# A change to a kernel

A Trainium2 kernel in Tile for eight cores. Each change is traced through the code before it is run; then its result is given, and at the end why.

## The kernel

This version passes the check below. Lines that stand in the diff are not repeated here, as marked.

~~~python
import contextlib
import concourse.bass as bass
import concourse.tile as tile
from concourse import mybir
DT = mybir.dt
F32, BF16, FP16 = DT.float32, DT.bfloat16, DT.float16
ALU = mybir.AluOpType
AF = mybir.ActivationFunctionType
AX = mybir.AxisListType
MESH = ("core_a", "core_b", "hbm")
# ... lines 11 to 18 stand in the diff
CAUSAL = -1e9
SCALE = HD ** -0.5
GROUPS = [list(range(8))]
def input_shard_spec():
    return {
        "x": (MESH, None, None),
        "ctx_1024": (MESH, None, None),
        "L0_ffn_w_gate": (MESH, None),
        "L0_ffn_w_up": (MESH, None),
        "L0_ffn_w_down": (None, MESH),
    }
def kernel(tc, ins, outs):
    nc = tc.nc
    out = outs[0]
    V, S, G, PE = nc.vector, nc.scalar, nc.gpsimd, nc.tensor
    with contextlib.ExitStack() as es:
        cp = es.enter_context(tc.sbuf_pool(name="const", bufs=1))
        wp = es.enter_context(tc.sbuf_pool(name="work", bufs=2))
        sp = es.enter_context(tc.sbuf_pool(name="small", bufs=4))
        ps_a = es.enter_context(tc.psum_pool(name="ps_a", bufs=2))
        ps_b = es.enter_context(tc.psum_pool(name="ps_b", bufs=2))
        ps_d = es.enter_context(tc.psum_pool(name="ps_d", bufs=2))
        ps_o = es.enter_context(tc.psum_pool(name="ps_o", bufs=1))
        ps_m = es.enter_context(tc.psum_pool(name="ps_m", bufs=1))
        pro_stack = contextlib.ExitStack()
        pro = pro_stack.enter_context(tc.sbuf_pool(name="pro", bufs=1))
        wide = [False]
        turn = [0]
        def pm(shape, dtype=F32):
            if not wide[0]:
                return ps_m.tile(shape, dtype, name="m")
            turn[0] += 1
            pool, nm = ((ps_a, "a"), (ps_b, "b"), (ps_a, "a"), (ps_b, "b"), (ps_m, "m"))[turn[0] % 5]
            return pool.tile(shape, dtype, name=nm)
# ... lines 53 to 119 stand in the diff
            mv = sp.tile([P, 2], F32, name="mv")
            V.bn_aggr(mv[:], st[:])
            rs = sp.tile([P, 2], F32, name="rs")
            V.tensor_scalar(rs[:, 0:1], mv[:, 1:2], EPS, None, ALU.add)
# ... lines 124 to 135 stand in the diff
            rs = ln_stats(x_sb[:, t])
# ... lines 137 to 142 stand in the diff
            pq = pm([P, T])
            for c in range(NC):
                PE.matmul(pq[:], wattn[:, c, b * P:(b + 1) * P], hT[:, c], start=c == 0, stop=c == NC - 1)
            raw = pro.tile([P, T], BF16, name="qraw", bufs=2)
            V.tensor_scalar(raw[:], pq[:], colf[:, b:b + 1], None, ALU.add)
            pc = ps_d.tile([P, T], F32, name="d")
            PE.matmul(pc[:], cen[:], raw[:], start=True, stop=True)
            sq = pro.tile([P, T], BF16, name="sq", bufs=2)
# ... lines 151 to 229 stand in the diff
            pp = pm([P, D])
            for c in range(NC):
# ... lines 232 to 263 stand in the diff
            h2 = wp.tile([P, D], BF16, name="h")
            G.tensor_scalar(h2[:], x1[:], rs[:, 0:1], rs[:, 1:2], ALU.mult, ALU.add)
            h2T = wp.tile([P, NC, P], BF16, name="h2T")
            transpose_tile(h2T[:], h2[:], NC)
            xq = wp.tile([P, 4, P], BF16, name="xq", bufs=3)
            pq = pm([P, 4, P])
            for b in range(4):
# ... lines 271 to 348 stand in the diff
            h3 = fp.tile([P, D], F32, name="h3")
            G.tensor_scalar(h3[:], x2[:], rs[:, 0:1], rs[:, 1:2], ALU.mult, ALU.add)
            am = sp.tile([P, 4], F32, name="am")
            V.tensor_reduce(am[:, 0:1], h3[:], AX.X, ALU.max, apply_absolute_value=True)
# ... lines 353 to 403 stand in the diff
                if step + 1 < NU:
# ... lines 405 to 415 stand in the diff
~~~

## The check

Each version is built for the chip and then run in the instruction-level simulator with its race detector on. The run must end, and the outputs must be finite and agree with the reference within bounds. A version can fail by a data race, a semaphore race, a deadlock, NaN or inf, wrong values, a read of memory that it has not written, or a refusal by the build. The simulator fills memory that was never written with NaN and refuses most reads of bytes that still belong to an earlier tile. Tile gives a tile its slot at its first write; tiles of one tag take their slots in the order in which the code first writes them, while other ready work may be reordered; a deadlock over slots is found when the kernel is built.

## Change 1, to the kernel above

~~~diff
--- before.py
+++ after.py
@@ -11,8 +11,9 @@
 P, T, D, H, HD, INNER = 128, 512, 512, 16, 32, 2048
 NT = T // P
 NC = D // P
-UH = 8
+UH = 4
 NU = NT * H // UH
+UT = H // UH
 NCH = 8
 EPS = 1e-5
 NEG = -1e30
@@ -53,67 +54,64 @@
         x_sb = cp.tile([P, NT, D], BF16, name="x_sb")
         xr = ins["x"][0].rearrange("(t p) d -> p t d", p=P)
         nc.sync.dma_start(out=x_sb[:, 0:2], in_=xr[:, 0:2])
-        nc.sync.dma_start(out=x_sb[:, 2:4], in_=xr[:, 2:4])
         wattn = pro.tile([P, NC, 3 * D], BF16, name="wattn")
         war = ins["L0_attn_W_attn"][:, :].rearrange("(c p) o -> p c o", p=P)
         for c in range(NC):
             nc.scalar.dma_start(out=wattn[:, c], in_=war[:, c])
+        nc.sync.dma_start(out=x_sb[:, 2:4], in_=xr[:, 2:4])
+        rvec = {}
+        for n, w in (("L0_attn_b_attn", 3 * D), ("L0_attn_q_gamma", HD), ("L0_attn_q_beta", HD), ("L0_attn_k_gamma", HD),
+                     ("L0_attn_k_beta", HD), ("L0_xattn_bk", D), ("L0_xattn_bv", D), ("L0_xattn_bq", D),
+                     ("L0_attn_b_proj", D), ("L0_xattn_bo", D)):
+            rvec[n] = cp.tile([1, w], BF16, name="row" + n)
+        small = list(rvec)
+        def load_rows(names):
+            for n in names:
+                nc.sync.dma_start(out=rvec[n][:], in_=ins[n][:].unsqueeze(0))
+        load_rows(small[0:5])
         ctxT = pro.tile([P, NC, T], BF16, name="ctxT")
         nc.sync.dma_start_transpose(out=ctxT[:], in_=ins["ctx_1024"][0])
         wT = {}
         for n in ("Wk", "Wv", "Wq", "Wo"):
             wT[n] = (pro if n in ("Wk", "Wv") else cp).tile([P, NC, D], BF16, name="wT" + n)
+        for n in ("Wk", "Wv"):
             nc.sync.dma_start_transpose(out=wT[n][:], in_=ins["L0_xattn_" + n][:, :])
+        load_rows(small[5:])
+        wproj = cp.tile([P, NC, D], BF16, name="wproj")
+        nc.sync.dma_start(out=wproj[:], in_=ins["L0_attn_W_proj"][:, :].rearrange("(c p) o -> p c o", p=P))
+        nc.sync.dma_start_transpose(out=wT["Wq"][:], in_=ins["L0_xattn_Wq"][:, :])
         wl = pro.tile([P, 3, 1024], BF16, name="wl")
         nc.sync.dma_start_transpose(out=wl[:, 0].rearrange("p (c o) -> p c o", c=NC), in_=ins["L0_ffn_w_gate"][:, :])
         nc.sync.dma_start_transpose(out=wl[:, 1].rearrange("p (c o) -> p c o", c=NC), in_=ins["L0_ffn_w_up"][:, :])
         nc.sync.dma_start_transpose(out=wl[:, 2].rearrange("p (c o) -> p c o", c=2), in_=ins["L0_ffn_w_down"][:, :])
-        rows = {}
-        colb = cp.tile([P, 16], BF16, name="colb")
-        gb = cp.tile([P, 4], BF16, name="gb")
-        with nc.allow_non_contiguous_dma(reason="bias columns"):
-            nc.gpsimd.dma_start(out=colb[:, 0:8], in_=ins["L0_attn_b_attn"][0:2 * D].rearrange("(c p) -> p c", p=P))
-            for j, n in enumerate(("q_gamma", "q_beta", "k_gamma", "k_beta")):
-                for r in range(4):
-                    nc.gpsimd.dma_start(out=gb[r * HD:(r + 1) * HD, j:j + 1], in_=ins["L0_attn_" + n][:].unsqueeze(1))
-            nc.gpsimd.dma_start(out=colb[:, 8:12], in_=ins["L0_xattn_bq"][:].rearrange("(c p) -> p c", p=P))
-            nc.gpsimd.dma_start(out=colb[:, 12:16], in_=ins["L0_xattn_bk"][:].rearrange("(c p) -> p c", p=P))
-        for n in ("L0_attn_b_attn", "L0_attn_b_proj", "L0_xattn_bv", "L0_xattn_bo"):
-            rows[n] = cp.tile([1, D], BF16, name="row" + n)
-            nc.scalar.dma_start(out=rows[n][:], in_=ins[n][ins[n].shape[0] - D:].unsqueeze(0))
-        wproj = cp.tile([P, NC, D], BF16, name="wproj")
-        nc.scalar.dma_start(out=wproj[:], in_=ins["L0_attn_W_proj"][:, :].rearrange("(c p) o -> p c o", p=P))
+        nc.sync.dma_start_transpose(out=wT["Wo"][:], in_=ins["L0_xattn_Wo"][:, :])
         def const(shape, dtype, name, value):
             t = cp.tile(shape, dtype, name=name)
             V.memset(t[:], value)
             return t
         neghalf = const([P, 1], F32, "neghalf", -0.5)
         eps_col = const([P, 1], F32, "eps_col", EPS)
+        magic = const([P, 1], F32, "magic", -1536.0)
         ident = const([P, P], BF16, "ident", 0.0)
         G.affine_select(out=ident[:], in_=ident[:], compare_op=ALU.not_equal, fill=1.0, base=0, pattern=[[-1, P]], channel_multiplier=1)
         cmask = const([P, P], BF16, "cmask", 0.0)
         G.affine_select(out=cmask[:], in_=cmask[:], compare_op=ALU.is_ge, fill=CAUSAL, base=0, pattern=[[-1, P]], channel_multiplier=1)
+        hmask = const([P, 4], F32, "hmask", 1.0)
+        G.affine_select(out=hmask[:], in_=hmask[:], compare_op=ALU.is_ge, fill=0.0, base=0, pattern=[[-HD, 4]], channel_multiplier=1)
+        G.affine_select(out=hmask[:], in_=hmask[:], compare_op=ALU.is_ge, fill=0.0, base=HD - 1, pattern=[[HD, 4]], channel_multiplier=-1)
         ones_row = const([1, P], BF16, "ones_row", 1.0)
         ones_bf = const([P, P], BF16, "ones_bf", 1.0)
         ones_f = const([P, P], F32, "ones_f", 1.0)
-        hmask = const([P, 4], F32, "hmask", 1.0)
-        G.affine_select(out=hmask[:], in_=hmask[:], compare_op=ALU.is_ge, fill=0.0, base=0, pattern=[[-HD, 4]], channel_multiplier=1)
-        G.affine_select(out=hmask[:], in_=hmask[:], compare_op=ALU.is_ge, fill=0.0, base=HD - 1, pattern=[[HD, 4]], channel_multiplier=-1)
         blk = const([P, P], BF16, "blk", 1.0 / HD)
         V.tensor_tensor(blk[:].rearrange("p (a b) -> p a b", a=4), blk[:].rearrange("p (a b) -> p a b", a=4),
                         hmask[:].unsqueeze(2).to_broadcast([P, 4, HD]), ALU.mult)
         cen = cp.tile([P, P], BF16, name="cen")
         V.tensor_tensor(cen[:], ident[:], blk[:], ALU.subtract)
+        ident16 = cp.tile([P, P], FP16, name="ident16")
+        V.tensor_copy(ident16[:], ident[:])
         tgt = cp.tile([P, UH, 8], F32, name="tgt")
         for j in range(8):
-            V.memset(tgt[:, :, j:j + 1], float(2 * (31 - j) - T))
-        colf = cp.tile([P, 16], F32, name="colf")
-        V.tensor_copy(colf[:], colb[:])
-        gbf = cp.tile([P, 4], F32, name="gbf")
-        V.tensor_copy(gbf[:], gb[:])
-        V.tensor_scalar(gbf[:, 0:2], gbf[:, 0:2], SCALE, None, ALU.mult)
-        bqs = cp.tile([P, 4], F32, name="bqs")
-        V.tensor_scalar(bqs[:], colf[:, 8:12], SCALE, None, ALU.mult)
+            V.memset(tgt[:, :, j:j + 1], float(2 * (31 - j) - T - 1))
         def ln_stats(src):
             st = sp.tile([P, 6], F32, name="st")
             V.bn_stats(st[:], src)
@@ -124,12 +122,18 @@
             G.tensor_tensor(rs[:, 0:1], rs[:, 0:1], neghalf[:], ALU.pow)
             V.tensor_scalar(rs[:, 1:2], mv[:, 0:1], rs[:, 0:1], -1.0, ALU.mult, ALU.mult)
             return rs
-        def transpose_tile(dst, src, n, copy=None):
+        def transpose_tile(dst, src, n):
             for a in range(0, n, 4):
                 pt = pm([P, 4, P], BF16)
                 for c in range(4):
                     PE.transpose(pt[:, c], src[:, (a + c) * P:(a + c + 1) * P], ident[:])
-                (copy or S.copy)(dst[:, a:a + 4], pt[:])
+                S.copy(dst[:, a:a + 4], pt[:])
+        def transpose_q(dst, src, n):
+            for a in range(0, n, 4):
+                pt = pm([P, 4, P], FP16)
+                for c in range(4):
+                    PE.transpose(pt[:, c], src[:, (a + c) * P:(a + c + 1) * P], ident16[:])
+                S.activation(dst[:, a:a + 4], pt[:], AF.Identity, bias=magic[:])
         wide[0] = True
         hT = pro.tile([P, NC, T], BF16, name="hT")
         for t in range(NT):
@@ -137,6 +141,22 @@
             h = wp.tile([P, D], BF16, name="h")
             S.activation(h[:], x_sb[:, t], AF.Identity, bias=rs[:, 1:2], scale=rs[:, 0:1])
             transpose_tile(hT[:, :, t * P:(t + 1) * P], h[:], NC)
+        pc0 = ps_d.tile([P, 20], F32, name="d")
+        def column(j, row):
+            PE.matmul(pc0[:, j:j + 1], row, ones_row[0:1, 0:1], start=True, stop=True)
+        for j in range(8):
+            column(j, rvec["L0_attn_b_attn"][:, j * P:(j + 1) * P])
+        for j, n in enumerate(("q_gamma", "q_beta", "k_gamma", "k_beta")):
+            rep = cp.tile([1, 4, HD], BF16, name="rep" + n)
+            V.tensor_copy(rep[:], rvec["L0_attn_" + n][:].unsqueeze(1).to_broadcast([1, 4, HD]))
+            column(8 + j, rep[:].rearrange("p a b -> p (a b)"))
+        for j in range(4):
+            column(12 + j, rvec["L0_xattn_bk"][:, j * P:(j + 1) * P])
+            column(16 + j, rvec["L0_xattn_bq"][:, j * P:(j + 1) * P])
+        colf = cp.tile([P, 20], F32, name="colf")
+        V.tensor_copy(colf[:], pc0[:])
+        V.tensor_scalar(colf[:, 8:10], colf[:, 8:10], SCALE, None, ALU.mult)
+        V.tensor_scalar(colf[:, 16:20], colf[:, 16:20], SCALE, None, ALU.mult)
         qT = cp.tile([P, 4, T], BF16, name="qT")
         kpad = cp.tile([P, H, T], BF16, name="kpad")
         for b in (0, 4, 1, 5, 2, 6, 3, 7):
@@ -151,79 +171,76 @@
             S.activation(sq[:], pc[:], AF.Square)
             pv = pm([P, T])
             PE.matmul(pv[:], blk[:], sq[:], start=True, stop=True)
-            lnv = pro.tile([P, T], F32, name="lnv", bufs=2)
-            S.activation(lnv[:], pv[:], AF.Ln, bias=eps_col[:])
-            S.activation(lnv[:], lnv[:], AF.Exp, scale=-0.5)
-            j = 0 if b < 4 else 2
+            rstd = pro.tile([P, T], F32, name="rstd", bufs=2)
+            S.activation(rstd[:], pv[:], AF.Abs_reciprocal_sqrt, bias=eps_col[:])
+            j = 8 if b < 4 else 10
             qn = pro.tile([P, T], BF16, name="qn", bufs=2)
-            V.scalar_tensor_tensor(qn[:], pc[:], gbf[:, j:j + 1], lnv[:], ALU.mult, ALU.mult)
+            V.scalar_tensor_tensor(qn[:], pc[:], colf[:, j:j + 1], rstd[:], ALU.mult, ALU.mult)
             if b < 4:
-                V.tensor_scalar(qT[:, b], qn[:], gbf[:, j + 1:j + 2], None, ALU.add)
+                V.tensor_scalar(qT[:, b], qn[:], colf[:, j + 1:j + 2], None, ALU.add)
             else:
-                V.tensor_scalar(qn[:], qn[:], gbf[:, j + 1:j + 2], None, ALU.add)
                 for r in range(4):
-                    G.tensor_scalar(kpad[:, (b - 4) * 4 + r], qn[:], hmask[:, r:r + 1], 1.0, ALU.mult, ALU.mult)
+                    G.tensor_scalar(kpad[:, (b - 4) * 4 + r], qn[:], colf[:, j + 1:j + 2], hmask[:, r:r + 1], ALU.add, ALU.mult)
         vaug = cp.tile([P, NT, H, HD + 1], BF16, name="vaug")
         G.memset(vaug[:, :, :, HD:HD + 1], 1.0)
         for t in range(NT):
             pv = pm([P, D])
             for c in range(NC):
                 PE.matmul(pv[:], hT[:, c, t * P:(t + 1) * P], wattn[:, c, 2 * D:], start=c == 0, stop=False)
-            PE.matmul(pv[:], ones_row[:], rows["L0_attn_b_attn"][:], start=False, stop=True)
-            V.tensor_copy(vaug[:, t, :, 0:HD], pv[:].rearrange("p (h d) -> p h d", h=H))
+            PE.matmul(pv[:], ones_row[:], rvec["L0_attn_b_attn"][:, 2 * D:], start=False, stop=True)
+            S.copy(vaug[:, t, :, 0:HD], pv[:].rearrange("p (h d) -> p h d", h=H))
         xkpad = cp.tile([P, H, T], BF16, name="xkpad")
-        for b in range(4):
-            pk = pm([P, T])
-            for c in range(NC):
-                PE.matmul(pk[:], wT["Wk"][:, c, b * P:(b + 1) * P], ctxT[:, c], start=c == 0, stop=c == NC - 1)
-            kt = pro.tile([P, T], BF16, name="qn", bufs=2)
-            S.activation(kt[:], pk[:], AF.Identity, bias=colf[:, 12 + b:13 + b])
-            for r in range(4):
-                G.tensor_scalar(xkpad[:, b * 4 + r], kt[:], hmask[:, r:r + 1], 1.0, ALU.mult, ALU.mult)
         xvaug = cp.tile([P, NT, H, HD + 1], BF16, name="xvaug")
-        G.memset(xvaug[:, :, :, HD:HD + 1], 1.0)
-        for t in range(NT):
-            pv = pm([P, D])
-            for c in range(NC):
-                PE.matmul(pv[:], ctxT[:, c, t * P:(t + 1) * P], wT["Wv"][:, c], start=c == 0, stop=False)
-            PE.matmul(pv[:], ones_row[:], rows["L0_xattn_bv"][:], start=False, stop=True)
-            V.tensor_copy(xvaug[:, t, :, 0:HD], pv[:].rearrange("p (h d) -> p h d", h=H))
-        wscale = cp.tile([P, 8], F32, name="wscale")
+        def context_kv():
+            for b in range(4):
+                pk = pm([P, T])
+                for c in range(NC):
+                    PE.matmul(pk[:], wT["Wk"][:, c, b * P:(b + 1) * P], ctxT[:, c], start=c == 0, stop=c == NC - 1)
+                kt = pro.tile([P, T], BF16, name="kt", bufs=2)
+                S.activation(kt[:], pk[:], AF.Identity, bias=colf[:, 12 + b:13 + b])
+                for r in range(4):
+                    V.tensor_scalar(xkpad[:, b * 4 + r], kt[:], hmask[:, r:r + 1], None, ALU.mult)
+            G.memset(xvaug[:, :, :, HD:HD + 1], 1.0)
+            for t in range(NT):
+                pv = pm([P, D])
+                for c in range(NC):
+                    PE.matmul(pv[:], ctxT[:, c, t * P:(t + 1) * P], wT["Wv"][:, c], start=c == 0, stop=False)
+                PE.matmul(pv[:], ones_row[:], rvec["L0_xattn_bv"][:], start=False, stop=True)
+                S.copy(xvaug[:, t, :, 0:HD], pv[:].rearrange("p (h d) -> p h d", h=H))
+        wscale = cp.tile([P, 9], F32, name="wscale")
         wall = cp.tile([P, 8, 3, 1024], BF16, name="wall")
-        parts = cp.tile([P, 4], F32, name="wparts")
-        V.memset(parts[:], 0.0)
-        for wi in range(3):
-            junk = pro.tile([P, 1024], BF16, name="junk")
-            S.activation(junk[:], wl[:, wi], AF.Abs, accum_out=parts[:, wi:wi + 1])
-        allp = cp.tile([P, 8, 4], F32, name="allp")
-        with tc.collective(replica_groups=GROUPS, shared_outs=[allp[:]], sems=1) as cc:
-            cc.remote_dma_broadcast_einops(allp[:], parts[:], remote_sem=cc.sems[0], repeat="R p f -> S p R f")
-            cc.wait_inc(cc.sems[0], 16, acquire=[allp[:]])
-        tot = cp.tile([P, 4], F32, name="wtot")
-        V.tensor_reduce(tot[:], allp[:].rearrange("p r f -> p f r"), AX.X, ALU.add)
-        pt = pm([P, 4])
-        PE.matmul(pt[:, 0:3], ones_f[:], tot[:, 0:3], start=True, stop=True)
-        V.tensor_scalar(wscale[:, 0:3], pt[:, 0:3], 1.0 / (D * INNER), 1e-5, ALU.mult, ALU.max)
-        V.reciprocal(wscale[:, 3:6], wscale[:, 0:3])
-        wt = wl
-        for wi in range(3):
-            G.tensor_scalar(wt[:, wi], wl[:, wi], wscale[:, 3 + wi:4 + wi], 192.0, ALU.mult, ALU.add)
-            G.tensor_scalar(wt[:, wi], wt[:, wi], 193.0, 191.0, ALU.min, ALU.max)
-            G.tensor_scalar(wt[:, wi], wt[:, wi], -192.0, 1.0, ALU.add, ALU.mult)
-        with tc.collective(replica_groups=GROUPS, shared_outs=[wall[:]], sems=1) as cc:
-            cc.remote_dma_broadcast_einops(wall[:].rearrange("p r a b -> p r (a b)"), wt[:].rearrange("p a b -> p (a b)"),
-                                           remote_sem=cc.sems[0], repeat="R p f -> S p R f")
-            cc.wait_inc(cc.sems[0], 16, acquire=[wall[:]])
-        wide[0] = False
-        pro_stack.close()
-        fp = es.enter_context(tc.sbuf_pool(name="ffn", bufs=1))
-        gath = fp.tile([P, 1, 8, D], BF16, name="gath")
+        def ffn_weights():
+            parts = cp.tile([P, 4], F32, name="wparts")
+            V.memset(parts[:], 0.0)
+            for wi in range(3):
+                junk = pro.tile([P, 1024], BF16, name="junk")
+                S.activation(junk[:], wl[:, wi], AF.Abs, accum_out=parts[:, wi:wi + 1])
+            allp = cp.tile([P, 8, 4], F32, name="allp")
+            with tc.collective(replica_groups=GROUPS, shared_outs=[allp[:]], sems=1) as cc:
+                cc.remote_dma_broadcast_einops(allp[:], parts[:], remote_sem=cc.sems[0], repeat="R p f -> S p R f")
+                cc.wait_inc(cc.sems[0], 16, acquire=[allp[:]])
+            tot = cp.tile([P, 4], F32, name="wtot")
+            V.tensor_reduce(tot[:], allp[:].rearrange("p r f -> p f r"), AX.X, ALU.add)
+            pt = pm([P, 4])
+            PE.matmul(pt[:, 0:3], ones_f[:], tot[:, 0:3], start=True, stop=True)
+            V.tensor_scalar(wscale[:, 0:3], pt[:, 0:3], 1.0 / (D * INNER), 1e-5, ALU.mult, ALU.max)
+            V.tensor_scalar(wscale[:, 3:6], wscale[:, 0:3], 0.5, None, ALU.mult)
+            V.tensor_scalar(wscale[:, 6:9], wscale[:, 0:3], -0.5, None, ALU.mult)
+            for wi in range(3):
+                neg = pro.tile([P, 1024], BF16, name="junk")
+                V.tensor_scalar(neg[:], wl[:, wi], wscale[:, 6 + wi:7 + wi], None, ALU.is_lt)
+                V.scalar_tensor_tensor(wl[:, wi], wl[:, wi], wscale[:, 3 + wi:4 + wi], neg[:], ALU.is_gt, ALU.subtract)
+            with tc.collective(replica_groups=GROUPS, shared_outs=[wall[:]], sems=1) as cc:
+                cc.remote_dma_broadcast_einops(wall[:].rearrange("p r a b -> p r (a b)"), wl[:].rearrange("p a b -> p (a b)"),
+                                               remote_sem=cc.sems[0], repeat="R p f -> S p R f")
+                cc.wait_inc(cc.sems[0], 16, acquire=[wall[:]])
+        x1s, xqs, x2s, osb, selfo = {}, {}, {}, {}, {}
         outr = out.rearrange("r (t p) d -> t p r d", p=P)
-        x1s, xqs, x2s, osb = {}, {}, {}, {}
+        obank = ps_o.tile([P, 3, UH, HD + 1], F32, name="obank")
         def normalize(o, o_ps):
-            rec = sp.tile([P, 8, 1], F32, name="rec")
+            rec = sp.tile([P, UH, 1], F32, name="rec")
             V.reciprocal(rec[:], o_ps[:, :, HD:HD + 1])
-            V.tensor_tensor(o, o_ps[:, :, 0:HD], rec[:].to_broadcast([P, 8, HD]), ALU.mult)
+            V.tensor_tensor(o, o_ps[:, :, 0:HD], rec[:].to_broadcast([P, UH, HD]), ALU.mult)
         def project(o, w, brow):
             oT = wp.tile([P, NC, P], BF16, name="oT")
             transpose_tile(oT[:], o[:].rearrange("p h d -> p (h d)"), NC)
@@ -232,32 +249,33 @@
                 PE.matmul(pp[:], oT[:, c], w[:, c], start=c == 0, stop=False)
             PE.matmul(pp[:], ones_row[:], brow[:], start=False, stop=True)
             return pp
-        def phase_self(i):
+        def self_head(i, h):
             nk = i + 1
-            mx = sp.tile([P, H], F32, name="mx")
-            o = wp.tile([P, H, HD], BF16, name="o")
-            for h in range(H):
-                if h % 8 == 0:
-                    o_ps = ps_o.tile([P, 8, HD + 1], F32, name="o_ps")
-                s = ps_a.tile([P, T], F32, name="a")
-                PE.matmul(s[:, 0:nk * P], qT[:, h // 4, i * P:nk * P], kpad[:, h, 0:nk * P], start=True, stop=False)
-                PE.matmul(s[:, i * P:nk * P], ident[:], cmask[:], start=False, stop=True)
-                V.tensor_reduce(mx[:, h:h + 1], s[:, 0:nk * P], AX.X, ALU.max)
-                dg = wp.tile([P, P], BF16, name="dg", bufs=4)
-                G.tensor_scalar(dg[:], ident[:], mx[:, h:h + 1], -1.0, ALU.mult, ALU.mult)
-                st = ps_d.tile([P, 4, P], F32, name="d")
-                for j in range(nk):
-                    PE.matmul(st[:, j], kpad[:, h, j * P:(j + 1) * P], qT[:, h // 4, i * P:nk * P], start=True, stop=False)
-                    PE.matmul(st[:, j], ones_bf[:], dg[:], start=False, stop=j != i)
-                    if j == i:
-                        PE.matmul(st[:, j], cmask[:], ident[:], start=False, stop=True)
-                pT = wp.tile([P, 4, P], BF16, name="pT", bufs=2)
-                S.activation(pT[:, 0:nk], st[:, 0:nk], AF.Exp)
-                for j in range(nk):
-                    PE.matmul(o_ps[:, h % 8], pT[:, j], vaug[:, j, h], start=j == 0, stop=j == nk - 1)
-                if h % 8 == 7:
-                    normalize(o[:, h - 7:h + 1], o_ps)
-            pp = project(o, wproj, rows["L0_attn_b_proj"])
+            if h == 0:
+                selfo[i] = wp.tile([P, H, HD], BF16, name="o"), sp.tile([P, H], F32, name="mx")
+            o, mx = selfo[i]
+            if h % UH == 0:
+                selfo["ps"] = obank[:, 0]
+            s = ps_a.tile([P, T], F32, name="a")
+            PE.matmul(s[:, 0:nk * P], qT[:, h // 4, i * P:nk * P], kpad[:, h, 0:nk * P], start=True, stop=False)
+            PE.matmul(s[:, i * P:nk * P], ident[:], cmask[:], start=False, stop=True)
+            V.tensor_reduce(mx[:, h:h + 1], s[:, 0:nk * P], AX.X, ALU.max)
+            dg = wp.tile([P, P], BF16, name="dg", bufs=4)
+            G.tensor_scalar(dg[:], ident[:], mx[:, h:h + 1], -1.0, ALU.mult, ALU.mult)
+            st = ps_d.tile([P, 4, P], F32, name="d")
+            for j in range(nk):
+                PE.matmul(st[:, j], kpad[:, h, j * P:(j + 1) * P], qT[:, h // 4, i * P:nk * P], start=True, stop=False)
+                PE.matmul(st[:, j], ones_bf[:], dg[:], start=False, stop=j != i)
+                if j == i:
+                    PE.matmul(st[:, j], cmask[:], ident[:], start=False, stop=True)
+            pT = wp.tile([P, 4, P], BF16, name="pT", bufs=3)
+            S.activation(pT[:, 0:nk], st[:, 0:nk], AF.Exp)
+            for j in range(nk):
+                PE.matmul(selfo["ps"][:, h % UH], pT[:, j], vaug[:, j, h], start=j == 0, stop=j == nk - 1)
+            if h % UH == UH - 1:
+                normalize(o[:, h - UH + 1:h + 1], selfo["ps"])
+        def self_out(i):
+            pp = project(selfo[i][0], wproj, rvec["L0_attn_b_proj"])
             x1 = wp.tile([P, D], F32, name="x1", bufs=4)
             V.tensor_tensor(x1[:], pp[:], x_sb[:, i], ALU.add)
             rs = ln_stats(x1[:])
@@ -271,78 +289,71 @@
                 for c in range(NC):
                     PE.matmul(pq[:, b], wT["Wq"][:, c, b * P:(b + 1) * P], h2T[:, c], start=c == 0, stop=c == NC - 1)
             for b in range(4):
-                S.activation(xq[:, b], pq[:, b], AF.Identity, bias=bqs[:, b:b + 1], scale=SCALE)
+                S.activation(xq[:, b], pq[:, b], AF.Identity, bias=colf[:, 16 + b:17 + b], scale=SCALE)
             x1s[i], xqs[i] = x1, xq
-        piv, mneg, cnts, y8s, thr, ops = {}, {}, {}, {}, {}, {}
-        cands = {}
+        negs, y8s, thr, ops, cands, tops = {}, {}, {}, {}, {}, {}
+        cnts = cp.tile([P, NU, UH], F32, name="cnts")
         def scores(pool, nm, u, k):
-            h = (u % 2) * UH + k
+            h = (u % UT) * UH + k
             s = pool.tile([P, T], F32, name=nm)
-            PE.matmul(s[:], xqs[u // 2][:, h // 4], xkpad[:, h], start=True, stop=True)
+            PE.matmul(s[:], xqs[u // UT][:, h // 4], xkpad[:, h], start=True, stop=True, skip_group_check=True)
             return s
         def cand(u, k):
             if k == 0:
                 cands[u] = wp.tile([P, UH, NCH, 8], F32, name="cands")
+                tops[u] = wp.tile([P, UH, 3, 8], F32, name="tops")
             s = scores(ps_a, "a", u, k)
             for c in range(NCH):
                 V.max(cands[u][:, k, c], s[:, c * (T // NCH):(c + 1) * (T // NCH)])
-        def pivot(u):
-            t24 = wp.tile([P, UH, 3, 8], F32, name="t24")
-            for k in range(UH):
-                src = cands[u][:, k].rearrange("p c e -> p (c e)")
-                for r in range(3):
-                    V.max(t24[:, k, r], src)
-                    if r < 2:
-                        V.match_replace(src, t24[:, k, r], src, NEG)
-            piv[u] = sp.tile([P, UH], F32, name="piv")
-            mneg[u] = sp.tile([P, UH], F32, name="mneg")
-            hi = sp.tile([P, UH], F32, name="hi")
-            u24 = t24[:, :, 2, 7]
-            V.tensor_scalar(hi[:], u24, -1.0 - 2.0 ** -20, None, ALU.mult)
-            V.scalar_tensor_tensor(piv[u][:], u24, -1.0 + 2.0 ** -20, hi[:], ALU.mult, ALU.max)
-            V.tensor_scalar(mneg[u][:], t24[:, :, 0, 0], -1.0, None, ALU.mult)
-            cnts[u] = sp.tile([P, UH], F32, name="cnt")
-            y8s[u] = wp.tile([P, UH, 8], F32, name="y8")
+            src = cands[u][:, k].rearrange("p c e -> p (c e)")
+            for r in range(3):
+                V.max(tops[u][:, k, r], src)
+                if r < 2:
+                    V.match_replace(src, tops[u][:, k, r], src, NEG)
+            if k == UH - 1:
+                negs[u] = wp.tile([P, UH, 3, 8], F32, name="negs", bufs=3)
+                V.tensor_scalar(negs[u][:], tops[u][:], -1.0, None, ALU.mult)
         def below(u, k):
-            h = (u % 2) * UH + k
-            s = ps_b.tile([P, T], F32, name="b")
-            PE.matmul(s[:], xqs[u // 2][:, h // 4], xkpad[:, h], start=True, stop=False, skip_group_check=True)
+            if k == 0:
+                y8s[u] = wp.tile([P, UH, 8], F32, name="y8")
+            s = scores(ps_b, "b", u, k)
             sg = wp.tile([P, T], BF16, name="sgn", bufs=4)
-            S.activation(sg[:], s[:], AF.Sign, bias=piv[u][:, k:k + 1], accum_out=cnts[u][:, k:k + 1])
+            S.activation(sg[:], s[:], AF.Sign, bias=negs[u][:, k, 2, 7:8], accum_out=cnts[:, u, k:k + 1])
             pen = wp.tile([P, T], BF16, name="pen", bufs=4)
             G.tensor_scalar(pen[:], sg[:], 1.0, NEG, ALU.add, ALU.mult)
             PE.matmul(s[:], ident[:], pen[:], start=False, stop=True, skip_group_check=True)
             V.max(y8s[u][:, k], s[:])
-        def threshold(u):
-            oh = wp.tile([P, UH, 8], F32, name="oh")
-            V.tensor_tensor(oh[:], cnts[u][:].unsqueeze(2).to_broadcast([P, UH, 8]), tgt[:], ALU.is_equal)
-            V.tensor_tensor(oh[:], oh[:], y8s[u][:], ALU.mult)
-            thr[u] = sp.tile([P, UH], F32, name="thr")
-            V.tensor_reduce(thr[u][:], oh[:], AX.X, ALU.add)
+            if k == UH - 1:
+                oh = wp.tile([P, UH, 8], F32, name="oh")
+                V.tensor_tensor(oh[:], cnts[:, u].unsqueeze(2).to_broadcast([P, UH, 8]), tgt[:], ALU.is_equal)
+                V.tensor_tensor(oh[:], oh[:], y8s[u][:], ALU.mult)
+                thr[u] = sp.tile([P, UH], F32, name="thr")
+                V.tensor_reduce(thr[u][:], oh[:], AX.X, ALU.add)
         def attend(u, k):
-            h = (u % 2) * UH + k
-            i = u // 2
+            h = (u % UT) * UH + k
+            i = u // UT
             if k == 0:
-                ops[u] = ps_o.tile([P, UH, HD + 1], F32, name="o_ps")
+                ops[u] = obank[:, 1 + u % 2]
                 if i not in osb:
                     osb[i] = wp.tile([P, H, HD], BF16, name="ox")
             s = scores(ps_b, "b", u, k)
             lack = wp.tile([P, T], BF16, name="sgn", bufs=4)
             S.activation(lack[:], s[:], AF.Relu, bias=thr[u][:, k:k + 1], scale=-1.0)
             pen = wp.tile([P, T], BF16, name="pen", bufs=4)
-            G.tensor_scalar(pen[:], lack[:], NEG, mneg[u][:, k:k + 1], ALU.mult, ALU.add)
+            G.tensor_scalar(pen[:], lack[:], NEG, negs[u][:, k, 0, 0:1], ALU.mult, ALU.add)
             st = ps_d.tile([P, 4, P], F32, name="d")
             for j in range(4):
                 PE.matmul(st[:, j], xkpad[:, h, j * P:(j + 1) * P], xqs[i][:, h // 4], start=True, stop=False)
                 PE.matmul(st[:, j], pen[:, j * P:(j + 1) * P], ident[:], start=False, stop=True)
-            pT = wp.tile([P, 4, P], BF16, name="pT", bufs=2)
+            pT = wp.tile([P, 4, P], BF16, name="pT", bufs=3)
             S.activation(pT[:], st[:], AF.Exp)
             for j in range(4):
                 PE.matmul(ops[u][:, k], pT[:, j], xvaug[:, j, h], start=j == 0, stop=j == 3)
             if k == UH - 1:
-                normalize(osb[i][:, h - 7:h + 1], ops[u])
-        def phase_ffn(i):
-            pp = project(osb[i], wT["Wo"], rows["L0_xattn_bo"])
+                normalize(osb[i][:, h - UH + 1:h + 1], ops[u])
+        fst = {}
+        def ffn_in(i):
+            pp = project(osb[i], wT["Wo"], rvec["L0_xattn_bo"])
             x2 = fp.tile([P, D], F32, name="x2")
             V.tensor_tensor(x2[:], pp[:], x1s[i][:], ALU.add)
             rs = ln_stats(x2[:])
@@ -353,51 +364,59 @@
             V.tensor_scalar(am[:, 0:1], am[:, 0:1], 1e-5, 1.0 / 127, ALU.max, ALU.mult)
             V.reciprocal(am[:, 1:2], am[:, 0:1])
             V.tensor_scalar(am[:, 2:3], wscale[:, 0:1], am[:, 0:1], 0.5, ALU.mult, ALU.mult)
-            V.tensor_scalar(am[:, 3:4], wscale[:, 1:2], am[:, 0:1], am[:, 2:3], ALU.mult, ALU.mult)
+            V.tensor_tensor(am[:, 3:4], wscale[:, 1:2], am[:, 0:1], ALU.mult)
             q16 = fp.tile([P, D], FP16, name="q16")
-            V.tensor_scalar(q16[:], h3[:], am[:, 1:2], 1536.0, ALU.mult, ALU.add)
-            qb = fp.tile([P, D], BF16, name="qb")
-            V.tensor_scalar(qb[:], q16[:], -1536.0, None, ALU.add)
+            G.tensor_scalar(q16[:], h3[:], am[:, 1:2], 1536.0, ALU.mult, ALU.add)
             qbT = fp.tile([P, NC, P], BF16, name="qbT")
-            transpose_tile(qbT[:], qb[:], NC)
+            transpose_q(qbT[:], q16[:], NC)
             gu = fp.tile([P, INNER], F32, name="gu")
-            for k in range(4):
-                sl = slice(k * 512, (k + 1) * 512)
-                pg = pm([P, 512])
-                for c in range(NC):
-                    PE.matmul(pg[:], qbT[:, c], wall[:, 2 * k:2 * k + 2, 0, c * 256:(c + 1) * 256], start=c == 0, stop=c == NC - 1)
-                th = fp.tile([P, 512], F32, name="th", bufs=2)
-                S.activation(th[:], pg[:], AF.Tanh, scale=am[:, 2:3])
-                sg = fp.tile([P, 512], F32, name="sg")
-                V.scalar_tensor_tensor(sg[:], th[:], 1.0, pg[:], ALU.add, ALU.mult)
-                pu = pm([P, 512])
-                for c in range(NC):
-                    PE.matmul(pu[:], qbT[:, c], wall[:, 2 * k:2 * k + 2, 1, c * 256:(c + 1) * 256], start=c == 0, stop=c == NC - 1)
-                V.scalar_tensor_tensor(gu[:, sl], pu[:], am[:, 3:4], sg[:], ALU.mult, ALU.mult)
-            am2 = sp.tile([P, 4], F32, name="am2")
+            fst[i] = x2, am, qbT, gu
+        def ffn_gate(i, k):
+            x2, am, qbT, gu = fst[i]
+            pg = pm([P, 512])
+            for c in range(NC):
+                PE.matmul(pg[:], qbT[:, c], wall[:, 2 * k:2 * k + 2, 0, c * 256:(c + 1) * 256], start=c == 0, stop=c == NC - 1)
+            th = fp.tile([P, 512], F32, name="th", bufs=2)
+            S.activation(th[:], pg[:], AF.Tanh, scale=am[:, 2:3])
+            sg = fp.tile([P, 512], F32, name="sg")
+            V.scalar_tensor_tensor(sg[:], th[:], 1.0, pg[:], ALU.add, ALU.mult)
+            pu = pm([P, 512])
+            for c in range(NC):
+                PE.matmul(pu[:], qbT[:, c], wall[:, 2 * k:2 * k + 2, 1, c * 256:(c + 1) * 256], start=c == 0, stop=c == NC - 1)
+            V.scalar_tensor_tensor(gu[:, k * 512:(k + 1) * 512], pu[:], am[:, 3:4], sg[:], ALU.mult, ALU.mult)
+        def ffn_out(i):
+            x2, am, qbT, gu = fst[i]
+            am2 = sp.tile([P, 5], F32, name="am2")
             V.tensor_reduce(am2[:, 0:1], gu[:], AX.X, ALU.max, apply_absolute_value=True)
-            V.tensor_scalar(am2[:, 0:1], am2[:, 0:1], 1e-5, 1.0 / 127, ALU.max, ALU.mult)
+            V.tensor_scalar(am2[:, 0:1], am2[:, 0:1], am[:, 2:3], 1e-5, ALU.mult, ALU.max)
+            V.tensor_scalar(am2[:, 0:1], am2[:, 0:1], 1.0 / 127, None, ALU.mult)
             V.reciprocal(am2[:, 1:2], am2[:, 0:1])
+            V.tensor_tensor(am2[:, 3:4], am2[:, 1:2], am[:, 2:3], ALU.mult)
             V.tensor_tensor(am2[:, 2:3], wscale[:, 2:3], am2[:, 0:1], ALU.mult)
             g16 = fp.tile([P, INNER], FP16, name="g16")
-            V.tensor_scalar(g16[:], gu[:], am2[:, 1:2], 1536.0, ALU.mult, ALU.add)
-            gq = fp.tile([P, INNER], BF16, name="gq")
-            V.tensor_scalar(gq[:], g16[:], -1536.0, None, ALU.add)
+            V.tensor_scalar(g16[:], gu[:], am2[:, 3:4], 1536.0, ALU.mult, ALU.add)
             gqT = fp.tile([P, 16, P], BF16, name="gqT")
-            transpose_tile(gqT[:], gq[:], 16)
+            transpose_q(gqT[:], g16[:], 16)
             pd = pm([P, D])
             for c in range(16):
                 PE.matmul(pd[:], gqT[:, c], wall[:, c // 2, 2, (c % 2) * 512:(c % 2) * 512 + 512], start=c == 0, stop=c == 15)
             x3 = wp.tile([P, D], BF16, name="x3")
             V.scalar_tensor_tensor(x3[:], pd[:], am2[:, 2:3], x2[:], ALU.mult, ALU.add)
-            with tc.collective(replica_groups=GROUPS, shared_outs=[gath[:, 0]], sems=1) as cc:
-                cc.remote_dma_broadcast_einops(gath[:, 0], x3[:], remote_sem=cc.sems[0], repeat="R p f -> S p R f")
-                cc.wait_inc(cc.sems[0], 16, acquire=[gath[:, 0]])
-            nc.sync.dma_start(out=outr[i], in_=gath[:, 0])
-        phase_self(0)
+            gath = fp.tile([P, 8, D], BF16, name="gath")
+            with tc.collective(replica_groups=GROUPS, shared_outs=[gath[:]], sems=1) as cc:
+                cc.remote_dma_broadcast_einops(gath[:], x3[:], remote_sem=cc.sems[0], repeat="R p f -> S p R f")
+                cc.wait_inc(cc.sems[0], 16, acquire=[gath[:]])
+            nc.sync.dma_start(out=outr[i], in_=gath[:])
+        for h in range(H):
+            self_head(0, h)
+        self_out(0)
+        context_kv()
+        ffn_weights()
+        wide[0] = False
+        pro_stack.close()
+        fp = es.enter_context(tc.sbuf_pool(name="ffn", bufs=1))
         for step in range(-1, NU + 1):
-            if step + 1 < NU and (step + 1) % 2 == 0 and (step + 1) // 2 + 1 < NT:
-                phase_self((step + 1) // 2 + 1)
+            si, sq_ = (step + 1) // UT + 1, (step + 1) % UT
             for k in range(UH):
                 if 0 <= step < NU:
                     below(step, k)
@@ -405,11 +424,24 @@
                     cand(step + 1, k)
                 if step - 1 >= 0:
                     attend(step - 1, k)
-            if 0 <= step < NU:
-                threshold(step)
-            if step + 1 < NU:
-                pivot(step + 1)
-            if step - 1 >= 0 and (step - 1) % 2 == 1:
+                if si < NT:
+                    self_head(si, sq_ * UH + k)
+            if si < NT and sq_ == UT - 1:
+                self_out(si)
+            fi, fq = (step - 1) // UT, (step - 1) % UT
+            if step >= 1 and fq == UT - 1:
                 if step == NU:
                     wide[0] = True
-                phase_ffn((step - 1) // 2)
+                    ffn_in(fi)
+                    for k in range(4):
+                        ffn_gate(fi, k)
+                    ffn_out(fi)
+                else:
+                    ffn_in(fi)
+            elif step >= UT + 1:
+                fi -= 1
+                if fq < 2:
+                    ffn_gate(fi, 2 * fq)
+                    ffn_gate(fi, 2 * fq + 1)
+                else:
+                    ffn_out(fi)
~~~

### Trace

1. Hunks in order.
 - Constants: UH 8→4, NU 8→16, UT=4.
 - Loads: all bias rows become `rvec` tiles in `cp`, on the sync queue; `colb`, `gb`, `rows`, `gbf` and `bqs` go.
 - Constants added: `magic`, `ident16`; new `tgt` values; `transpose_q` added.
 - `pc0` (tag "d") builds the bias columns by matmul into `colf` [P,20], with four `rep` tiles.
 - q/k norm: `rstd` by `Abs_reciprocal_sqrt`; `kpad` with two pointer scalars.
 - `context_kv` (new tag `kt`) and `ffn_weights` (ternary by comparison) become functions.
 - `obank` [P,3,UH,HD+1] replaces the `o_ps` tiles.
 - Self heads and the FFN are spread over steps; `negs`, `tops` and `cnts` replace `piv`, `mneg`, `t24` and `cnt`; `gath` becomes a tile per FFN.

2. Bias columns. `column(j, row)` has stationary [1,128] and moving [1,1], so the output is [128,1]. Columns 0–7 are the q and k biases, 8–11 gamma/beta, 12–15 bk, 16–19 bq. All 20 are written before `V.tensor_copy(colf[:], pc0[:])`. Each `start=True` clears the bank's bits but not its data, as the Trainium skill's PSUM page says, so earlier columns survive. SCALE falls on 8:10 (q gamma, q beta) and 16:20 (bq). Gamma and bk now come by HWDGE, which cannot cast; their input dtype is not printed. Other biases were already loaded uncast into BF16 from the scalar queue, so a mismatch is only possible.

3. Norm and kpad. Both pointer scalars of `G.tensor_scalar(kpad..., colf[...], hmask[...], ALU.add, ALU.mult)` are F32 in SBUF, and every operand is in SBUF, so GpSimd is legal. (qn+beta)*mask is the old value. Whether the name `Abs_reciprocal_sqrt` has a table is not settled by the printed lines.

4. Threshold. Does the removed pivot margin break the count? `negs[u][:, k, 2, 7:8]` is exactly minus the 24th candidate, and `scores` repeats the same matmul operands, so the pivot element has Sign 0. With m elements above, the sum is m-(511-m)=2m-511. `y8[j]` has rank m+2+j; rank 32 needs m=30-j, giving -451-2j. The constant `2*(31-j)-T-1` is -451-2j. For j=0 and 7: -451 and -465, m=30 and 23. The pen is NEG for Sign 0, so the pivot is masked as well. Exact ties at the pivot would spoil a row, but are rare in F32.

5. obank. Size 3*4*33*4=1584 bytes, one bank. PSUM banks: a 2, b 2, d 2, o 1, m 1 = 8. Do two open groups meet in it? In one k trip `attend` issues its four obank matmuls j=0..3, then `self_head` issues its nk; each group ends before the next starts in code order, and later starts clear bits, not finished sums. A tensor's same-bank PE pair keeps queue order, and reads by `normalize` are serialized by bank. Slots 1+u%2 alternate; slot 0 is rewritten only after its `normalize`. It closes on that ordering.

6. Scores. `below` now has stop=True, then `start=False` onto the same "b" bank. The stop flag does not change bits, per the PSUM page, so the penalty still adds.

7. Step schedule. Step -1: cand(0), self heads 0–3 of row 1. Step 2: heads 12–15, then `self_out(1)`; cand(4) needs xqs[1] at step 3. Step 4: `ffn_in(0)`; 5: gates 0,1; 6: gates 2,3; 7: `ffn_out(0)`; 8: `ffn_in(1)`. Step 16: row 3 whole. `x2`, `gu` and `qbT` with one slot are released before the next `ffn_in`. `negs[u]` is written at step u-1 and last read at u+1: three are live, bufs=3. `xq` with 3, `ox` with 2 and `am` with 4 suffice. No slot cycle appears.

8. FFN and ternary. neg = w < -s/2, then (w > s/2) - neg, gives round-and-clip including ties to 0. The moved factor `am[:, 2:3]` enters through `am2[:, 0:1]` and `am2[:, 3:4]`. FP16 at 1536 has unit spacing; `magic` subtracts it after the transpose. Values agree.

9. Space while `pro` is open with `cp`, `wp`, `sp`. Does it still fit? Bytes per partition, padded to 32. `cp`:
 - x_sb 4096; rvec 3072+256+5*1024=8448; Wq and Wo 8192; wproj 4096: 24832.
 - three columns 96; ident, cmask, hmask, ones_row, ones_bf, ones_f, blk, cen, ident16: 2336; tgt 128; rep 1024; colf 96: 28512.
 - qT 4096, kpad and xkpad 32768, vaug and xvaug 8448: 73824.
 - wscale 64, wall 49152, parts 32, allp 128, tot 32, cnts 256: 123488.

10. `wp`: h, oT, h2T, o 8192; xq 3072; x1 8192; dg 1024; pT 3072; cands 2048; tops 768; negs 1152; y8 256; sgn and pen 8192; oh 256; ox 2048; x3 2048: 40320. `sp`: seven tags of 32 and mx of 64, times 4: 1152. Subtotal 164960.

11. `pro`: wattn 12288, ctxT 4096, Wk and Wv 8192, wl 6144, hT 4096, qraw 2048, sq 2048, rstd 4096, qn 2048, kt 2048, junk 2048: 49152. Total 214112. The SBUF page gives 224 KiB less a 16 KiB descriptor scratch, 208 KiB = 212992. The excess is 1120 bytes.

12. Calibration by the passing version: `cp` 117760, `wp` 41472, `sp` about 1664, `pro` 47104, about 208000, which fits by about 5 KB. The growth is `rvec` (+4352), `rep` (+1024), `kt` (+2048), pT (+1024), the new tags `tops` (+768) and `negs` (+1152), and small constants, against savings mainly in cands and t24. Could [1, w] rows cost less? No: the allocator reserves their bytes on all 128 partitions. Without the 32-byte padding the total falls by only about 640 bytes, still above the limit. `pro_stack.close()` comes after `context_kv` and `ffn_weights`, so `kt`, `wall` and everything in `pro` coexist in the plan. The `ffn` pool, placed afterwards, is smaller.

13. Weighing. Schedule, values, PSUM and slots close. The space sum exceeds the documented usable size by about 1 KiB, and would be met in the build on every schedule. The remaining doubt is whether the limit used is exactly 208 KiB ("≈") and whether pools reserve every tag for their whole life. Next come the unprinted gamma dtype and the activation name, which would also be refusals. The forecast is a build refusal for lack of SBUF space. Should it fit, the riskiest access is the shared `obank`, closed by complete groups in code order.

Verdict before the run: the build refuses it (chance of passing: 42 in 100).

### Result

The version was refused by the build.

~~~text
ValueError: Not enough space for pool "pro" with 48 kb per partition, max_allocated=0 in MemoryType.SB. There was 46.75 kb per partition left
Pool allocated at kernel.py:51
~~~

## Trying a fix

Steps 11 and 12 found this fault. The message's 48 kb is step 11's 49152 bytes for "pro"; only 46.75 kb was left, so 1.25 kb is missing. Giving `kt` the old tag `qn`, of equal shape, dtype and `bufs=2`, returns the 2048 bytes that the new tag added.

~~~diff
--- before.py
+++ after.py
@@ -197,5 +197,5 @@
                 for c in range(NC):
                     PE.matmul(pk[:], wT["Wk"][:, c, b * P:(b + 1) * P], ctxT[:, c], start=c == 0, stop=c == NC - 1)
-                kt = pro.tile([P, T], BF16, name="kt", bufs=2)
+                kt = pro.tile([P, T], BF16, name="qn", bufs=2)
                 S.activation(kt[:], pk[:], AF.Identity, bias=colf[:, 12 + b:13 + b])
                 for r in range(4):
~~~

The pool falls to 46 kb against 46.75 kb left, and the later "ffn" pool needs about 36 kb. The first two `kt` wait for earlier `qn` readers, which all precede `context_kv` and need nothing from it, and the other two for the readers of the first two, which precede them and need nothing from them, so no slot cycle arises. The refusal may have hidden other faults: the gamma dtype under HWDGE, the activation name, the groups sharing `obank`, or the per-FFN `gath` tile under remote writes. These leave a moderate risk. Chance of passing: 77 in 100.

The patched version passed the check.

The run confirms that the build accepts the pool plan and that every check passes; the patched version was not run on a chip. The patch cures the fault. It gives up the separate slots of `kt`, which now waits for the last readers of `qn`. The tag `qraw` has the same shape, dtype and `bufs` and would free the same bytes, though no run tested it.

## Why change 1 failed

A pool must fit, with every tag times its `bufs`, into what the pools opened before it leave free; the message states this for "pro". Before the change the context keys were written under `name="qn", bufs=2`, after the `qn` tiles of the norm loop, and cost no bytes of their own. The smaller `rows` tiles, the absence of `rep` tiles and two `pT` buffers also left more for `pro`.

On a chip. The build refuses this version, so no program exists and nothing reaches a chip.

The trace in hindsight. The forecast of a build refusal for lack of SBUF space was right. Steps 9 to 12 decided it. Step 11 is slightly off in "The excess is 1120 bytes": the message gives 1280. The other pools' 164960 plus the 47872 left make 212832, 160 below the 212992 used as the limit; what takes those 160 is not printed.

The patched version keeps the gamma loads, `Abs_reciprocal_sqrt`, `obank` and the step schedule, so the doubts in steps 2, 3, 5 and 7 close for this check. The size in the refusal equals the sum of all tags of `pro`, which bears out that a pool's tags are reserved together. No second fault showed.

To carry over. When a change gives a tile its own tag in a pool that is nearly full, or makes a pool opened before it larger, as more `[1, w]` rows do, add up every tag times its `bufs` for all pools open at once. A row on one partition still costs its bytes on all 128.
